# A change to a kernel

A Trainium2 kernel in raw Bass for eight cores. Each change is traced through the code before it is run; then its result is given, and at the end why.

## The inputs

From the reference program:

~~~python
kernel_name = 'mk_metaformer_d1_conv_nchw384_898b98'
~~~

The reference program's inputs, by name, type and shape, before any split over the cores:

~~~text
x: float32 [4, 384, 64, 64]
L0_conv_ln_w: float32 [96]
L0_conv_ln_b: float32 [96]
L0_conv_w_qkv: float32 [128, 96]
L0_conv_bn1_g: float32 [128]
L0_conv_bn1_b: float32 [128]
L0_conv_bn1_m: float32 [128]
L0_conv_bn1_v: float32 [128]
L0_conv_w_proj: float32 [384, 384]
L0_conv_bn2_g: float32 [384]
L0_conv_bn2_b: float32 [384]
L0_conv_bn2_m: float32 [384]
L0_conv_bn2_v: float32 [384]
L0_ffn_c_fc_1: float32 [1536, 32]
L0_ffn_c_fc_2: float32 [1, 12]
L0_ffn_c_proj_1: float32 [32, 1536]
L0_ffn_c_proj_2: float32 [12, 1]
~~~

## The kernel

This version passes the check below. Parts that the changes do not touch are left out, as marked.

~~~python
from contextlib import ExitStack
from itertools import chain
import numpy as np
import concourse.bass as bass
from concourse import mybir
F32, F16, BF16 = mybir.dt.float32, mybir.dt.float16, mybir.dt.bfloat16
ALU = mybir.AluOpType
ACT = mybir.ActivationFunctionType
AX = mybir.AxisListType
ds = bass.ds
B, C, H, W = 4, 384, 64, 64
N = H * W
CORES = 8
SHARES = CORES // B
OWN = N // SHARES
P = 128
PD, QK = 96, 16
QKV = 2 * QK + PD
KT = C // P
CH = 512
NCH = N // CH
NG = OWN // CH
TPC = CH // P
SKIP = C - PD
NT = N // P
DFF, DR, DB = 1536, 32, 12
JT = DFF // P
NSTK = 6 * QK
NROW = NSTK + 3
VP = 2 * PD + 2
VN = 2 * PD + 1
KPU = 2
NU = NT // KPU
UW = KPU * CH
RING = 4
LN_IN_EPS, LN_ATTN_EPS, LN_FFN_EPS, BN_EPS = 1e-6, 1e-5, 1e-5, 1e-5
F16_TOP = 2.0 ** 14
SKIP_SCALE = 2.0 ** 9
U_SCALE = 2.0 ** 9
W_TOP = 2.0 ** 12
TINY = 1e-30
SCALE = QK ** -0.5
EXP_SHIFT = 10 / SCALE
POOL_LOW = tuple(i for i in range(NU) if i not in (2, 7, 12))
DVE_HIGH = (2, 7)
DVE_LOW = tuple(i for i in range(NU) if i not in POOL_LOW)
ACT_HIGH = tuple(i for i in range(NU) if i not in DVE_HIGH)
NMX = TPC * NCH
LEAD = 3
SKIP_AT = (1, 3, 4, 7)
assert len(SKIP_AT) == NG
MAX_AT = [2, 0, 3, 3, 2, 2, 0, 3, 3, 3, 1, 0, 3, 3, 2, 2]
MAX_ROWS_AT = 11
FINISH_AT = (3, 5, 8, 13, 14)
LAST_FINISH_AT = (3, 5, 8, 10, 11)
assert len(FINISH_AT) == TPC + 1
MAX_EARLY = sum(MAX_AT[MAX_ROWS_AT:])
assert sum(MAX_AT) == NMX
N_QKV_LOADS, N_LOADS = 4, 14
TERMS = 3 * KT
PRODUCTS_AHEAD = (6, 6, 6, 0)
PRODUCTS_AT = [5] * 6 + [2] * 2 + [5, 5, 4, 3] + [2] * 6 + [3] * 6 + [3] * 3
assert sum(PRODUCTS_AHEAD) + sum(PRODUCTS_AT) == (NG - 1) * TPC * TERMS
DOWN_AFTER, Z_COPY_AFTER, Z_TURN_AFTER, LAST_TURN_AT = 6, 15, 19, (8, 10, 11)
EARLY_TURNS = {0: (0, 0, 5), 1: (0, 1, 4), 2: (0, 2, 5), 3: (1, 0, 4), 4: (1, 1, 5), 5: (1, 2, 4)}
EARLY_PRODUCTS, PRODUCTS_FROM = 6, 6
EARLY_OUT = (8, 9, 11, 12)
NORMALISE_AT, SPLIT_AT = 13, 15
WP_SCALED_AT, WP_HIGH_AT, WP_LOW_AT = (0, 4), (0, 8), (2, 13)
FC_HIGH_AT, FC_LOW_AT, FOLD_AT, SHIFT_AT = (1, 6), (2, 15), (3, 2), (3, 5)
MXC = NMX + 2
UP_BANKS = (0, 1, 2)
Z_BANK = 3
TILE_BANKS = (4, 5, 7)
TURN_BANK = 6
Z_AT = CH // 2
RESULTS_POOL = ((0, 1, 2, 3), (0, 1, 2, 3), (), (3,))
RESULTS_DVE = ((), (), (0, 1, 2, 3), (0, 1, 2))
LAST_STORES = (0, 3, 1, 2)
FIRST_MAX_BANKS = (4, 5, 6)
ROW_BANK, SET_UP_BANK = 3, 7
def first_max_bank(c, t):
    return FIRST_MAX_BANKS[(c * TPC + t) % len(FIRST_MAX_BANKS)]
def tile_bank(q, t):
    return TILE_BANKS[t % 2] if q == 0 else TILE_BANKS[((q - 1) * TPC + t) % len(TILE_BANKS)]
def u_bank(q):
    return Z_BANK if q == 0 else TURN_BANK
def max_tiles_at(i):
    first = sum(MAX_AT[MAX_ROWS_AT:i]) if i >= MAX_ROWS_AT else MAX_EARLY + sum(MAX_AT[:i])
    return range(first, first + MAX_AT[i])
def build(nc, A):
    ctx = ExitStack()
    with ctx:
        def sb(name, shape, dt=F32):
            return ctx.enter_context(nc.sbuf_tensor(name, shape, dt))
        def sem(name):
            return ctx.enter_context(nc.semaphore(name))
# ... lines 98 to 104 left out
        bias_qkv = sb("bias_qkv", [P, QKV])
# ... lines 106 to 120 left out
        ks = sb("ks", [P, N], BF16)
        qs = sb("qs", [P, OWN], BF16)
        vs = sb("vs", [P, NT, VP], F16)
        xm_hi = sb("xm_hi", [P, NG * TPC, C], F16)
        xm_lo = sb("xm_lo", [P, NG * TPC, C], F16)
        xtok = sb("xtok", [P, NCH, TPC, C])
        wide = sb("wide", [P, N])
# ... lines 128 to 133 left out
        p32 = pool32[:, 0:RING * UW].rearrange("p (r n) -> p r n", r=RING)
        p_hi = pool32[:, 4096:6144].bitcast(F16).rearrange("p (r n) -> p r n", r=RING)
        p_lo = pool32[:, 6144:8192].bitcast(F16).rearrange("p (r n) -> p r n", r=RING)
# ... lines 137 to 139 left out
        qkvf = sb("qkvf", [P, 2, TPC, QKV])
# ... lines 141 to 148 left out
        skip_s = sb("skip_s", [P, 2, TPC])
        skip_b = sb("skip_b", [P, 2, TPC])
        mxp = sb("mxp", [P, TPC, NCH])
        nm = sb("nm", [P, TPC])
        nmr = sb("nmr", [P, TPC])
        nms = sb("nms", [P, TPC, 3], BF16)
        acs = sb("acs", [P, TPC, VP])
        attn = sb("attn", [P, TPC, PD])
        rsum = sb("rsum", [P, TPC])
        cst = sb("cst", [P, 2, TPC, 6])
        cmv = sb("cmv", [P, 2, TPC, 2])
# ... lines 160 to 180 left out
        ps = ctx.enter_context(nc.psum_tensor("ps", [P, 8, 512], F32))
        def bank16(b, dt):
            return ps[:, b, :].bitcast(dt)
        w_loaded = sem("w_loaded")
        set_dve = sem("set_dve")
        set_pe = sem("set_pe")
        set_pool = sem("set_pool")
# ... lines 188 to 221 left out
        v_lo = sem("v_lo")
        st_ready = sem("st_ready")
        exp_done = sem("exp_done")
        high_act = sem("high_act")
        high_dve = sem("high_dve")
        low_dve = sem("low_dve")
        low_pool = sem("low_pool")
        pv_done = sem("pv_done")
        mx_ready = sem("mx_ready")
        mx_free = sem("mx_free")
        nm_step = sem("nm_step")
        acs_ready = sem("acs_ready")
        passed = sem("passed")
        post = sem("post")
        xt_ready = sem("xt_ready")
# ... lines 237 to 289 left out
        def _(pe):
            mm = pe.matmul
            def set_up_qkv():
                pe.wait_ge(w1_ready, 1)
                pe.transpose(ps[0:PD, SET_UP_BANK, 0:P], w1, ident[:, :])
                mm(ps[:, ROW_BANK, 0:P], ones[:, :], diag[:, :], start=True, stop=True).then_inc(set_pe, 1)
            def set_up_scales():
                pe.wait_ge(tau_ready, 1)
                for k in range(KT):
                    mm(ps[:, ROW_BANK, k * P:(k + 1) * P], ones[:, :], diag_bn[:, k, :], start=True, stop=True)
                mm(ps[0:PD, SET_UP_BANK, 0:1], ident[:, 2 * QK:], sc[:, 3:4], start=True, stop=True)
                pe.transpose(ps[0:4, SET_UP_BANK, 8:8 + P], tops[:, :], ident[:, :]).then_inc(set_pe, 1)
            def set_up_tops():
                pe.wait_ge(tops_ready, 1)
                mm(ps[:, SET_UP_BANK, 256:260], ones[0:4, :], diag_top, start=True, stop=True).then_inc(set_pe, 1)
# ... lines 305 to 325 left out
            def max_tile(gq, g, idx):
                t, c = divmod(idx, NCH)
                pe.wait_ge(mx_free, gq * MXC + idx + 1)
                mm(ps[:, 4 + idx % 2, :], qs[0:NSTK, ds(g * CH + t * P, P)], ks[0:NSTK, c * CH:(c + 1) * CH],
                   start=True, stop=True).then_inc(mx_ready, 1)
            def first_max_chunk(c):
                pe.wait_ge(stk_copied, c + 1)
                for t in range(TPC):
                    n = c * TPC + t
                    pe.wait_ge(mx_free, n + 3 - len(FIRST_MAX_BANKS))
                    mm(ps[:, first_max_bank(c, t), :], qs[0:NSTK, t * P:(t + 1) * P], ks[0:NSTK, ds(c * CH, CH)],
                       start=True, stop=True).then_inc(mx_ready, 1)
            def max_rows(gq):
                pe.wait_ge(mx_free, gq * MXC + NMX + 1)
                pe.wait_ge(nm_step, (gq + 1) * 6)
                for t in range(TPC):
                    last = pe.transpose(bank16(4, BF16)[0:3, t * P:(t + 1) * P], nms[:, t, :], ident_b[:, :])
                last.then_inc(mx_ready, 1)
            def scores(gq, g, i):
                n = gq * NU + i
                if i == 0:
                    pe.wait_ge(mx_free, (gq + 1) * MXC + 2)
                pe.wait_ge(exp_done, n + 1)
                for h in range(KPU):
                    kt = KPU * i + h
                    last = mm(ps[:, 2 * (i % 2) + h, :], ks[0:NROW, kt * P:(kt + 1) * P], qs[0:NROW, ds(g * CH, CH)],
                              start=True, stop=True)
                last.then_inc(st_ready, 1)
            def values(gq, i, between=None):
                if i in POOL_LOW:
                    pe.wait_ge(low_pool, (gq + 1) * len(POOL_LOW) + (POOL_LOW.index(i) + 1))
                else:
                    pe.wait_ge(low_dve, (gq + 1) * len(DVE_LOW) + (DVE_LOW.index(i) + 1))
                if i == 0 and gq >= 1:
                    pe.wait_ge(acs_ready, gq * 2)
                for h in range(KPU):
                    if h == 1 and between:
                        between()
                    kt = KPU * i + h
                    for t in range(TPC):
                        acc = ps[:, 6 + t // 2, (t % 2) * VP:(t % 2) * VP + VN]
                        at = h * CH + t * P
                        mm(acc, p_hi[:, i % RING, at:at + P], vs[:, kt, 0:VN],
                           start=(kt == 0 and t % 2 == 0), stop=False, skip_group_check=True)
                        last = mm(acc[:, 0:PD + 1], p_lo[:, i % RING, at:at + P], vs[:, kt, 0:PD + 1],
                                  start=False, stop=(kt == NT - 1), skip_group_check=True)
                last.then_inc(pv_done, 1)
            def group(gq, g, left):
                products = project(0)
                for i in range(NU):
                    tiles = list(max_tiles_at(i))
                    if left == 0 and i in EARLY_TURNS:
                        turn_input(*EARLY_TURNS[i])
                    def next_max():
                        if tiles and i < MAX_ROWS_AT and left >= 1:
                            max_tile(gq + 1, g + 1, tiles.pop(0))
                        if tiles and i > MAX_ROWS_AT and left >= 2:
                            max_tile(gq + 2, g + 2, tiles.pop(0))
                    next_max()
                    if i + LEAD < NU:
                        scores(gq, g, i + LEAD)
                    elif left >= 1:
                        scores(gq + 1, g + 1, i + LEAD - NU)
                    next_max()
                    if left == 0 and i == NU - 1:
                        pe.wait_ge(exp_done, NG * NU + 2)
                        for k in range(KT):
                            turn_input(2, k, UP_BANKS[k])
                    values(gq, i, next_max)
                    if left == 0 and i >= PRODUCTS_FROM:
                        for _ in range(EARLY_PRODUCTS):
                            next(products, None)
                    if i == MAX_ROWS_AT and left >= 1:
                        max_rows(gq + 1)
            def turn_input(q, k, bank):
                if k == 0:
                    pe.wait_ge(post, (q + 1) * 6)
                    pe.wait_ge(skip_lo, q + 1)
                if q <= 1 and q * KT + k >= 2:
                    pe.wait_ge(xt_copied, q * KT + k - 1)
                if q == NG - 1:
                    pe.wait_ge(acs_ready, NG * 2)
                    pe.wait_ge(xt_copied, q * KT + k)
                bk = bank16(bank, F16)
                for part, src in ((0, xm_hi), (1, xm_lo)):
                    for t in range(TPC):
                        last = pe.transpose(bk[:, part * CH + t * P:part * CH + (t + 1) * P],
                                            src[:, q * TPC + t, k * P:(k + 1) * P], ident_h[:, :])
                last.then_inc(xt_ready, 1)
            def project(q):
                terms = [(part, k, w) for k in range(KT) for part, w in ((0, wp_hi), (0, wp_lo), (1, wp_hi))]
                for t in range(TPC):
                    bk = ps[:, tile_bank(q, t), 0:C]
                    for n, (part, k, w) in enumerate(terms):
                        if n == 0:
                            pe.wait_ge(xt_copied, (q + 1) * KT)
                            if q == 0:
                                pe.wait_ge(wp_ready, 1)
                            if q == 0 and t < 2:
                                pe.wait_ge(xt_copied, 2 * KT)
                            elif q == 1 and t == 2:
                                pe.wait_ge(acs_ready, NG * 2)
                            elif q == 0 or q == 1 and t < 2:
                                pe.wait_ge(x1_ready, q * TPC + t - 1)
                            else:
                                pe.wait_ge(x1_ready, q * TPC + t + 1 - len(TILE_BANKS))
                        last = mm(bk, xc[q % 2][:, k, part, t * P:(t + 1) * P], w[:, k, :], start=(n == 0), stop=(n == TERMS - 1))
                        if n == TERMS - 1:
                            last.then_inc(y_ready, 1)
                        yield
# ... lines 436 to 468 left out
            def phase_c():
                products = chain(*(project(q) for q in range(1, NG)))
                for n in range(NG * JT + Z_TURN_AFTER - JT + 1):
                    q, j = divmod(n, JT)
                    if j == 0 and q < NG:
                        turn_u(q)
                        for _ in range(PRODUCTS_AHEAD[q]):
                            next(products)
                    if q < NG:
                        up(q, j)
                    if n in LAST_TURN_AT:
                        turn_input(NG - 1, LAST_TURN_AT.index(n), TURN_BANK)
                    if n < len(PRODUCTS_AT):
                        for _ in range(PRODUCTS_AT[n]):
                            next(products)
                    done, step = divmod(n - DOWN_AFTER, 4)
                    if step == 0 and 0 <= done < NG * JT // 4:
                        down(*divmod(done, JT // 4))
                    if n >= Z_TURN_AFTER and (n - Z_TURN_AFTER) % JT == 0:
                        turn_z((n - Z_TURN_AFTER) // JT)
# ... lines 489 to 513 left out
        def _(act):
# ... lines 515 to 575 left out
            def exponentials(gq, i):
                n = gq * NU + i
                scores = ps[:, 2 * (i % 2):2 * (i % 2) + 2, :]
                act.wait_ge(st_ready, n + 1)
                if i in ACT_HIGH:
                    act.wait_ge(pv_done, n + 1)
                    act.activation(p_hi[:, i % RING, :].rearrange("p (h n) -> p h n", h=KPU), scores, ACT.Exp,
                                   scale=SCALE).then_inc(high_act, 1)
                j = (i - RING) % NU
                if j in POOL_LOW:
                    act.wait_ge(low_pool, (gq + (1 if i >= RING else 0)) * len(POOL_LOW) + (POOL_LOW.index(j) + 1))
                else:
                    act.wait_ge(low_dve, (gq + (1 if i >= RING else 0)) * len(DVE_LOW) + (DVE_LOW.index(j) + 1))
                act.activation(p32[:, i % RING, :].rearrange("p (h n) -> p h n", h=KPU), scores, ACT.Exp,
                               scale=SCALE).then_inc(exp_done, 1)
            def group(g):
                for i in range(NU):
                    exponentials(g, i)
                    if (g, i) == WP_HIGH_AT:
                        act.wait_ge(wp_scaled, 1)
                        act.activation(wp_hi[:, :, :], wp_raw[:, :, :], ACT.Copy, scale=top[:, 5:6]).then_inc(wp_high, 1)
                    if (g, i) == FC_HIGH_AT:
                        act.activation(fc1[:, :], fc_raw[0:3 * DR, :], ACT.Copy, scale=top[0:3 * DR, 7:8]).then_inc(fc_high, 1)
            def gelu(q, j):
                n = q * JT + j
                act.wait_ge(h_ready, n + 1)
                if q >= 1 and j % 4 == 0:
                    act.wait_ge(down_done, (q - 1) * (JT // 4) + j // 4 + 1)
                act.activation(gel[:, j, :], ps[:, UP_BANKS[n % len(UP_BANKS)], :], ACT.Gelu, scale=gelu_scale[:, 0:1]).then_inc(g_ready, 1)
            def copy_z(q):
                act.wait_ge(down_done, (q + 1) * (JT // 4))
                if q >= 1:
                    act.wait_ge(zt_ready, q)
                act.activation(zs[:, :], ps[:, Z_BANK, :], ACT.Copy).then_inc(z_copied, 1)
            def copy_turned(q, k, bank):
                act.wait_ge(xt_ready, q * KT + k + 1)
                act.activation(xc[q % 2][:, k, :, :].rearrange("p a n -> p (a n)"), bank16(bank, F16),
                               ACT.Copy).then_inc(xt_copied, 1)
            def phase_c():
                for k in range(KT):
                    copy_turned(2, k, UP_BANKS[k])
                for n in range(NG * JT + Z_COPY_AFTER - JT + 1):
                    q, j = divmod(n, JT)
                    if q < NG:
                        gelu(q, j)
                    if n in LAST_TURN_AT:
                        copy_turned(NG - 1, LAST_TURN_AT.index(n), TURN_BANK)
                    if n >= Z_COPY_AFTER and (n - Z_COPY_AFTER) % JT == 0:
                        copy_z((n - Z_COPY_AFTER) // JT)
            def copy_row():
                act.wait_ge(set_pe, 2)
                act.activation(binv_row[:, :], ps[:, ROW_BANK, 0:C], ACT.Copy).then_inc(row_copied, 1)
# ... lines 628 to 647 left out
        def _(v):
# ... lines 649 to 652 left out
            def link(ins):
                steps[0] += 1
                ins.then_inc(set_dve, 1)
                v.wait_ge(set_dve, steps[0])
            def set_up_identities():
                link(v.tensor_copy(ident_h[:, :], ident[:, :]))
                link(v.tensor_copy(ident_b[:, :], ident[:, :]))
            link(v.memset(ones[:, :], 1.0))
            link(v.memset(expo[:, :], -0.5))
            link(v.memset(stk[:, :, :, NSTK:NROW], 1.0))
            link(v.memset(vs[:, :, PD:PD + 1], 1.0))
            def center_qkv():
                v.wait_ge(qkv_loaded, 16 * N_QKV_LOADS)
                link(v.tensor_scalar(bvar[:, 0:1], bn1[:, 3:4], BN_EPS, None, ALU.add))
                v.sem_inc(bn_var_ready, 1)
                v.tensor_tensor(w1, raw_qkv[:, :], ln[:, 0:PD], ALU.mult)
                link(v.tensor_tensor(junk, raw_qkv[:, :], ln[:, PD:], ALU.mult))
                v.tensor_reduce(sc[:, 1:2], w1, AX.X, ALU.add)
                link(v.tensor_reduce(sc[:, 0:1], junk, AX.X, ALU.add))
                v.tensor_scalar(sc[:, 1:2], sc[:, 1:2], 1.0 / PD, None, ALU.mult)
                link(v.tensor_tensor(sc[:, 0:1], sc[:, 0:1], bn1[:, 2:3], ALU.subtract))
                link(v.tensor_scalar(w1, w1, sc[:, 1:2], None, ALU.subtract))
                link(v.tensor_reduce(sc[:, 2:3], w1, AX.X, ALU.max, apply_absolute_value=True))
# ... lines 676 to 727 left out
            def late_set_up(at):
                if at == WP_SCALED_AT:
                    for k in range(KT):
                        last = v.scalar_tensor_tensor(wp_raw[:, k, :], wp_raw[:, k, :], col_scale[:, k:k + 1], binv_row[:, :],
                                                      ALU.mult, ALU.mult)
                    last.then_inc(wp_scaled, 1)
                if at == WP_LOW_AT:
                    v.wait_ge(wp_high, 1)
                    v.scalar_tensor_tensor(wp_lo[:, :, :], wp_raw[:, :, :], top[:, 5:6], wp_hi[:, :, :],
                                           ALU.mult, ALU.subtract).then_inc(wp_ready, 1)
                if at == FC_LOW_AT:
                    v.wait_ge(fc_high, 1)
                    v.scalar_tensor_tensor(fc1[DR:2 * DR, :], fc_raw[DR:2 * DR, :], top[DR:2 * DR, 7:8], fc1[DR:2 * DR, :],
                                           ALU.mult, ALU.subtract).then_inc(wp_ready, 1)
                if at == FOLD_AT:
                    link(v.tensor_reduce(sc[:, 7:8], fold[:, :], AX.X, ALU.max, apply_absolute_value=True))
                    link(v.tensor_scalar(sc[:, 8:9], sc[:, 7:8], TINY, 1.0 / U_SCALE, ALU.max, ALU.mult))
                    link(v.reciprocal(sc[:, 9:10], sc[:, 8:9]))
                    link(v.tensor_scalar(fold[:, :], fold[:, :], sc[:, 9:10], None, ALU.mult))
                    v.tensor_tensor(gelu_scale[:, :], top[:, 6:7], sc[:, 8:9], ALU.mult).then_inc(wp_ready, 1)
                if at == SHIFT_AT:
                    v.wait_ge(shift_step, 1)
                    v.wait_ge(skip_f, 1)
                    v.tensor_tensor(xtok[:, 0, :, :], xtok[:, 0, :, :],
                                    shift_row[:, :].unsqueeze(1).to_broadcast([P, TPC, C]), ALU.add).then_inc(residual_ready, 1)
# ... lines 753 to 769 left out
            def input_variance(j):
                v.wait_ge(a_stat, j * 2 + 2)
                if j >= 2:
                    v.wait_ge(a_rstd, j - 1)
                v.tensor_scalar(var[:, j % 2, 0, :], mv[:, j, :, 0, 1], LN_IN_EPS, None, ALU.add).then_inc(a_eps, 1)
            def attention_variance(j):
                v.wait_ge(a_eps, j + 1)
                v.scalar_tensor_tensor(var[:, j % 2, 1, :], var[:, j % 2, 0, :], LN_ATTN_EPS, mv[:, j, :, 1, 1],
                                       ALU.mult, ALU.add).then_inc(a_var, 1)
# ... lines 779 to 808 left out
            def max_tile(gq, idx):
                t, c = divmod(idx, NCH)
                v.wait_ge(mx_ready, gq * (NMX + 1) + idx + 1)
                v.tensor_reduce(mxp[:, t, c:c + 1], ps[:, 4 + idx % 2, :], AX.X, ALU.max).then_inc(mx_free, 1)
            def first_max(c, t):
                v.wait_ge(mx_ready, c * TPC + t + 1)
                v.tensor_reduce(mxp[:, t, c:c + 1], ps[:, first_max_bank(c, t), :], AX.X, ALU.max).then_inc(mx_free, 1)
            def max_parts(gq):
                v.wait_ge(mx_free, gq * MXC + NMX + 2)
                v.tensor_reduce(nmr[:, :], mxp[:, :, :], AX.X, ALU.max, negate=True).then_inc(nm_step, 1)
                v.wait_ge(nm_step, gq * 6 + 1)
                v.tensor_scalar(nm[:, :], nmr[:, :], EXP_SHIFT, None, ALU.add).then_inc(nm_step, 1)
                v.wait_ge(nm_step, gq * 6 + 2)
                v.tensor_copy(nms[:, :, 0], nm[:, :]).then_inc(nm_step, 1)
                v.wait_ge(nm_step, gq * 6 + 3)
                v.tensor_tensor(nmr[:, :], nm[:, :], nms[:, :, 0], ALU.subtract).then_inc(nm_step, 1)
                v.wait_ge(nm_step, gq * 6 + 4)
                v.tensor_copy(nms[:, :, 1], nmr[:, :]).then_inc(nm_step, 1)
                v.wait_ge(nm_step, gq * 6 + 5)
                v.tensor_tensor(nms[:, :, 2], nmr[:, :], nms[:, :, 1], ALU.subtract).then_inc(nm_step, 1)
            def max_rows(gq, g):
                v.wait_ge(mx_ready, (gq + 1) * (NMX + 1))
                v.tensor_copy(qs[NSTK:NROW, ds(g * CH, CH)], bank16(4, BF16)[0:3, 0:CH]).then_inc(mx_free, 2)
            def high_low(gq, i):
                n = gq * NU + i
                if i in DVE_HIGH:
                    v.wait_ge(exp_done, n + 3)
                    v.wait_ge(pv_done, n + 1)
                    v.tensor_copy(p_hi[:, i % RING, :], p32[:, i % RING, :]).then_inc(high_dve, 1)
                if i in DVE_LOW:
                    if i in DVE_HIGH:
                        v.wait_ge(high_dve, gq * len(DVE_HIGH) + (DVE_HIGH.index(i) + 1))
                    else:
                        v.wait_ge(high_act, gq * len(ACT_HIGH) + (ACT_HIGH.index(i) + 1))
                        v.wait_ge(exp_done, n + 3)
                    v.tensor_tensor(p_lo[:, i % RING, :], p32[:, i % RING, :], p_hi[:, i % RING, :],
                                    ALU.subtract).then_inc(low_dve, 1)
            def take_accumulators(gq):
                v.wait_ge(pv_done, (gq + 1) * NU + RING)
                for h in range(2):
                    v.tensor_copy(acs[:, 2 * h:2 * h + 2, 0:VN],
                                  ps[:, 6 + h, 0:2 * VP].rearrange("p (t n) -> p t n", t=2)[:, :, 0:VN]
                                  ).then_inc(acs_ready, 1)
            def finish_group(gq, g, step):
                at = ds(g * TPC, TPC)
                if step == 0:
                    v.wait_ge(acs_ready, (gq + 1) * 2)
                    v.reciprocal(rsum[:, :], acs[:, :, PD]).then_inc(post, 1)
                    v.tensor_tensor(attn[:, :, :], acs[:, :, 0:PD], acs[:, :, PD + 1:VN], ALU.add).then_inc(post, 1)
                if step == 1:
                    v.wait_ge(post, gq * 6 + 2)
                    v.tensor_tensor(attn[:, :, :], attn[:, :, :],
                                    rsum[:, :].unsqueeze(2).to_broadcast([P, TPC, PD]), ALU.mult).then_inc(post, 1)
                if step == 2:
                    v.wait_ge(post, gq * 6 + 3)
                    v.tensor_tensor(attn[:, :, :], attn[:, :, :],
                                    bias_qkv[:, 2 * QK:].unsqueeze(1).to_broadcast([P, TPC, PD]), ALU.add).then_inc(post, 1)
                if step == 3:
                    v.wait_ge(post, gq * 6 + 4)
                    v.tensor_scalar(xm_hi[:, at, 0:PD], attn[:, :, :], 0.0, None, ALU.max).then_inc(post, 1)
                if step == 4:
                    v.wait_ge(post, gq * 6 + 5)
                    v.scalar_tensor_tensor(xm_lo[:, at, 0:PD], attn[:, :, :], 0.0, xm_hi[:, at, 0:PD],
                                           ALU.max, ALU.subtract).then_inc(post, 1)
            def group(gq, g, first, left):
                for i in range(NU):
                    if i == 0 and not first:
                        take_accumulators(gq - 1)
                    for idx in max_tiles_at(i):
                        if i < MAX_ROWS_AT and left >= 1:
                            max_tile(gq + 1, idx)
                        if i > MAX_ROWS_AT and left >= 2:
                            max_tile(gq + 2, idx)
                    if i == MAX_ROWS_AT - 1 and left >= 1:
                        max_parts(gq + 1)
                    if i + 1 < NU:
                        high_low(gq, i + 1)
                    elif left >= 1:
                        high_low(gq + 1, 0)
                    if i == MAX_ROWS_AT and left >= 1:
                        max_rows(gq + 1, g + 1)
                    finish_at = FINISH_AT if left else LAST_FINISH_AT
                    if i in finish_at and not first:
                        finish_group(gq - 1, g - 1, finish_at.index(i))
                    late_set_up((g, i))
                    if left == 0 and i - 1 in EARLY_TURNS:
                        copy_turned(*EARLY_TURNS[i - 1])
                    if left == 0 and i in EARLY_OUT:
                        residual(0, EARLY_OUT.index(i))
                    if left == 0 and i == NORMALISE_AT:
                        normalise(0)
                    if left == 0 and i == SPLIT_AT:
                        split_u(0)
            def copy_turned(q, k, bank):
                v.wait_ge(xt_ready, q * KT + k + 1)
                v.tensor_copy(xc[q % 2][:, k, :, :].rearrange("p a n -> p (a n)"),
                              bank16(bank, F16)).then_inc(xt_copied, 1)
# ... lines 906 to 917 left out
            def tile_moments(q, t):
                v.wait_ge(c_stat, q * TPC + t + 1)
                v.sem_inc(passed, 1)
                v.bn_aggr(cmv[:, q % 2, t, :], cst[:, q % 2, t, :]).then_inc(c_moments, 1)
# ... lines 922 to 928 left out
            def normalise(q):
                tile_moments(q, TPC - 1)
                v.wait_ge(c_moments, (q + 1) * TPC)
                v.tensor_scalar(cvar[:, q % 2, :], cmv[:, q % 2, :, 1], LN_FFN_EPS, None, ALU.add).then_inc(c_var, 1)
                fold_tile(q, TPC - 1)
# ... lines 934 to 945 left out
            def copy_u(q):
                v.wait_ge(ut_ready, q + 1)
                v.tensor_copy(uc[:, q % 2, :], bank16(u_bank(q), F16)[0:3 * DR, 0:CH]).then_inc(ut_copied, 1)
            def copy_zt(q):
                v.wait_ge(zt_ready, q + 1)
                if q >= 2:
                    v.wait_ge(out_pool, sum(len(r) for r in RESULTS_POOL[:q - 1]))
                v.tensor_copy(ztok[:, q % 2, :, :].rearrange("p t a -> p (t a)"),
                              ps[:, TURN_BANK, Z_AT:Z_AT + TPC * DR]).then_inc(zt_copied, 1)
            def results(q):
# ... lines 956 to 961 left out
                for n in range(len(tiles) + 1):
# ... lines 963 to 967 left out
                    if 1 <= n:
                        t = tiles[n - 1]
                        v.wait_ge(spread_dve, before + n)
                        v.tensor_tensor(xtok[:, q, t, :], cent[:, t, :], xtok[:, q, t, :], ALU.add).then_inc(out_dve, 1)
            def phase_c():
                copy_u(0)
                take_accumulators(NG - 1)
                for step in range(TPC + 1):
                    finish_group(NG - 1, NG - 1, step)
                for q in range(1, NG):
                    for t in range(TPC):
                        residual(q, t)
                        if t == 0 and q >= 2:
                            copy_u(q - 1)
                    normalise(q)
                    if q >= 2:
                        copy_zt(q - 2)
                    split_u(q)
                copy_u(NG - 1)
                for q in range(NG - 2, NG):
                    copy_zt(q)
                    results(q)
            def phase_b():
                max_parts(0)
                max_rows(0, 0)
                for idx in range(MAX_EARLY):
                    max_tile(1, idx)
                high_low(0, 0)
                for g in range(NG):
                    group(g, g, g == 0, min(2, NG - 1 - g))
            center_qkv()
# ... lines 999 to 1036 left out
        def _(g):
            g.sem_inc(low_pool, len(POOL_LOW))
            def root(out, of, powers):
                return g.tensor_tensor(out, of, powers, ALU.pow)
            def rstd_a(j):
                g.wait_ge(a_var, j + 1)
                root(rstd[:, j, :, :].rearrange("p a t -> p (a t)"), var[:, j % 2, :, :].rearrange("p a t -> p (a t)"),
                     expo[:, :]).then_inc(a_rstd, 1)
            def split_qk(j):
# ... lines 1046 to 1050 left out
                g.wait_ge(qk_split, 3 * j + 2)
                g.tensor_tensor(parts[:, s, :, 2, :], rest[:, s, :, :], parts[:, s, :, 1, :], ALU.subtract).then_inc(qk_split, 1)
            def low_v(j):
                tiles = ds(j * TPC, TPC)
                g.wait_ge(v_hi, j + 1)
                g.tensor_tensor(vs[:, tiles, PD + 1:VN], qkvf[:, j % 2, :, 2 * QK:], vs[:, tiles, 0:PD],
                                ALU.subtract).then_inc(v_lo, 1)
            def low_skip(j):
                tiles = ds(j * TPC, TPC)
                g.wait_ge(skip_hi, j + 1)
                g.tensor_tensor(xm_lo[:, tiles, PD:C], skip[:, j % 2, :, :], xm_hi[:, tiles, PD:C],
                                ALU.subtract).then_inc(skip_lo, 1)
            def shift_residual(q):
                g.wait_ge(shift_step, 1)
                g.wait_ge(skip_f, q + 1)
                g.tensor_tensor(xtok[:, q, :, :], xtok[:, q, :, :],
                                shift_row[:, :].unsqueeze(1).to_broadcast([P, TPC, C]), ALU.add).then_inc(residual_ready, 1)
            def results(q):
# ... lines 1069 to 1075 left out
                for n, t in enumerate(RESULTS_POOL[q]):
                    g.wait_ge(spread_pool, before + n + 1)
                    g.tensor_tensor(xtok[:, q, t, :], spread[:, t, :], xtok[:, q, t, :], ALU.add).then_inc(out_pool, 1)
            def rstd_c(q, s):
                g.wait_ge(c_var, q + 1)
                g.tensor_tensor(crstd[:, s, :], cvar[:, s, :], expo[:, 0:TPC], ALU.pow).then_inc(c_rstd, 1)
            def low_parts(gq):
                for i in POOL_LOW:
                    if i in DVE_HIGH:
                        g.wait_ge(high_dve, gq * len(DVE_HIGH) + (DVE_HIGH.index(i) + 1))
                    else:
                        g.wait_ge(high_act, gq * len(ACT_HIGH) + (ACT_HIGH.index(i) + 1))
                    g.wait_ge(exp_done, gq * NU + i + 3)
                    g.tensor_tensor(p_lo[:, i % RING, :], p32[:, i % RING, :], p_hi[:, i % RING, :],
                                    ALU.subtract).then_inc(low_pool, 1)
            g.wait_ge(bn_var_ready, 1)
            root(binv[:, 0:1], bvar[:, 0:1], expo[:, 0:1]).then_inc(set_pool, 1)
# ... lines 1093 to 1129 left out
_WEIGHTS = {"L0_conv_ln_w": "ln_w", "L0_conv_ln_b": "ln_b", "L0_conv_w_qkv": "w_qkv",
# ... lines 1131 to 1134 left out
def shape_constants():
    return {"ident": np.eye(P, dtype=np.float32), "sum_parts": np.tile(np.eye(DR, dtype=np.float32), (P // DR, 1))}
def kernel(**inputs):
# ... lines 1138 to 1150 left out
    for core in range(CORES):
# ... lines 1152 to 1156 left out
    aps = {key[3:]: nc.dram_tensor(key, a.shape, mybir.dt.from_np(a.dtype), kind="ExternalInput").ap()
           for key, a in in_maps[0].items()}
    aps["out"] = nc.dram_tensor("out_0", (OWN, C), F32, kind="ExternalOutput").ap()
# ... lines 1160 to 1162 left out
    for core in range(CORES):
# ... lines 1164 to 1167 left out
~~~

## The check

Each version is built for the chip and then run in the instruction-level simulator with its race detector on. The run must end, and the outputs must be finite and agree with the reference within bounds. A version can fail by a data race, a semaphore race, a deadlock, NaN or inf, wrong values, a read of memory that it has not written, or a refusal by the build. The simulator fills memory that was never written with NaN and refuses most reads of bytes that still belong to an earlier tile.

## Change 1, to the kernel above

~~~diff
--- before.py
+++ after.py
@@ -41,19 +41,19 @@
 TINY = 1e-30
 SCALE = QK ** -0.5
 EXP_SHIFT = 10 / SCALE
-POOL_LOW = tuple(i for i in range(NU) if i not in (2, 7, 12))
-DVE_HIGH = (2, 7)
-DVE_LOW = tuple(i for i in range(NU) if i not in POOL_LOW)
-ACT_HIGH = tuple(i for i in range(NU) if i not in DVE_HIGH)
+FULL = (5, 13)
+DVE_LOW = (1, 9)
+POOL_LOW = tuple(i for i in range(NU) if i not in FULL + DVE_LOW)
+ACT_HIGH = tuple(i for i in range(NU) if i not in FULL)
+FULL_TILES = [KPU * i + h for i in FULL for h in range(KPU)]
 NMX = TPC * NCH
 LEAD = 3
 SKIP_AT = (1, 3, 4, 7)
 assert len(SKIP_AT) == NG
-MAX_AT = [2, 0, 3, 3, 2, 2, 0, 3, 3, 3, 1, 0, 3, 3, 2, 2]
+MAX_AT = [1, 2, 2, 2, 2, 2, 2, 2, 1, 3, 2, 0, 3, 3, 3, 2]
 MAX_ROWS_AT = 11
-FINISH_AT = (3, 5, 8, 13, 14)
-LAST_FINISH_AT = (3, 5, 8, 10, 11)
-assert len(FINISH_AT) == TPC + 1
+FINISH_AT = (3, 5, 6)
+FINISH_STEPS = 4
 MAX_EARLY = sum(MAX_AT[MAX_ROWS_AT:])
 assert sum(MAX_AT) == NMX
 N_QKV_LOADS, N_LOADS = 4, 14
@@ -85,6 +85,9 @@
     return TILE_BANKS[t % 2] if q == 0 else TILE_BANKS[((q - 1) * TPC + t) % len(TILE_BANKS)]
 def u_bank(q):
     return Z_BANK if q == 0 else TURN_BANK
+def acc_bank(g):
+    return 7 - g % 2
+SHIFT_COL = 400
 def max_tiles_at(i):
     first = sum(MAX_AT[MAX_ROWS_AT:i]) if i >= MAX_ROWS_AT else MAX_EARLY + sum(MAX_AT[:i])
     return range(first, first + MAX_AT[i])
@@ -121,6 +124,7 @@
         ks = sb("ks", [P, N], BF16)
         qs = sb("qs", [P, OWN], BF16)
         vs = sb("vs", [P, NT, VP], F16)
+        vf = sb("vf", [P, len(FULL_TILES), PD + 1])
         xm_hi = sb("xm_hi", [P, NG * TPC, C], F16)
         xm_lo = sb("xm_lo", [P, NG * TPC, C], F16)
         xtok = sb("xtok", [P, NCH, TPC, C])
@@ -149,11 +153,7 @@
         skip_s = sb("skip_s", [P, 2, TPC])
         skip_b = sb("skip_b", [P, 2, TPC])
         mxp = sb("mxp", [P, TPC, NCH])
-        nm = sb("nm", [P, TPC])
-        nmr = sb("nmr", [P, TPC])
         nms = sb("nms", [P, TPC, 3], BF16)
-        acs = sb("acs", [P, TPC, VP])
-        attn = sb("attn", [P, TPC, PD])
         rsum = sb("rsum", [P, TPC])
         cst = sb("cst", [P, 2, TPC, 6])
         cmv = sb("cmv", [P, 2, TPC, 2])
@@ -181,6 +181,12 @@
         ps = ctx.enter_context(nc.psum_tensor("ps", [P, 8, 512], F32))
         def bank16(b, dt):
             return ps[:, b, :].bitcast(dt)
+        def acc_tile(g, t):
+            return ps[:, acc_bank(g), t * (PD + 1):(t + 1) * (PD + 1)]
+        def acc_values(g):
+            return ps[:, acc_bank(g), 0:TPC * (PD + 1)].rearrange("p (t n) -> p t n", t=TPC)
+        def shift_of(g, n):
+            return ps[:, acc_bank(g), SHIFT_COL + n * TPC:SHIFT_COL + (n + 1) * TPC]
         w_loaded = sem("w_loaded")
         set_dve = sem("set_dve")
         set_pe = sem("set_pe")
@@ -223,14 +229,12 @@
         st_ready = sem("st_ready")
         exp_done = sem("exp_done")
         high_act = sem("high_act")
-        high_dve = sem("high_dve")
         low_dve = sem("low_dve")
         low_pool = sem("low_pool")
         pv_done = sem("pv_done")
         mx_ready = sem("mx_ready")
         mx_free = sem("mx_free")
         nm_step = sem("nm_step")
-        acs_ready = sem("acs_ready")
         passed = sem("passed")
         post = sem("post")
         xt_ready = sem("xt_ready")
@@ -337,7 +341,7 @@
                        start=True, stop=True).then_inc(mx_ready, 1)
             def max_rows(gq):
                 pe.wait_ge(mx_free, gq * MXC + NMX + 1)
-                pe.wait_ge(nm_step, (gq + 1) * 6)
+                pe.wait_ge(nm_step, (gq + 1) * 5)
                 for t in range(TPC):
                     last = pe.transpose(bank16(4, BF16)[0:3, t * P:(t + 1) * P], nms[:, t, :], ident_b[:, :])
                 last.then_inc(mx_ready, 1)
@@ -346,6 +350,8 @@
                 if i == 0:
                     pe.wait_ge(mx_free, (gq + 1) * MXC + 2)
                 pe.wait_ge(exp_done, n + 1)
+                if (i - 2) % NU in DVE_LOW:
+                    pe.wait_ge(low_dve, (gq + (1 if i >= 2 else 0)) * len(DVE_LOW) + DVE_LOW.index((i - 2) % NU) + 1)
                 for h in range(KPU):
                     kt = KPU * i + h
                     last = mm(ps[:, 2 * (i % 2) + h, :], ks[0:NROW, kt * P:(kt + 1) * P], qs[0:NROW, ds(g * CH, CH)],
@@ -354,21 +360,30 @@
             def values(gq, i, between=None):
                 if i in POOL_LOW:
                     pe.wait_ge(low_pool, (gq + 1) * len(POOL_LOW) + (POOL_LOW.index(i) + 1))
+                elif i in DVE_LOW:
+                    pe.wait_ge(low_dve, (gq + 1) * len(DVE_LOW) + (DVE_LOW.index(i) + 1))
                 else:
-                    pe.wait_ge(low_dve, (gq + 1) * len(DVE_LOW) + (DVE_LOW.index(i) + 1))
-                if i == 0 and gq >= 1:
-                    pe.wait_ge(acs_ready, gq * 2)
+                    pe.wait_ge(exp_done, gq * NU + i + 3)
+                if i == 0 and gq >= 2:
+                    pe.wait_ge(post, (gq - 1) * FINISH_STEPS)
                 for h in range(KPU):
                     if h == 1 and between:
                         between()
                     kt = KPU * i + h
                     for t in range(TPC):
-                        acc = ps[:, 6 + t // 2, (t % 2) * VP:(t % 2) * VP + VN]
+                        acc = acc_tile(gq, t)
                         at = h * CH + t * P
-                        mm(acc, p_hi[:, i % RING, at:at + P], vs[:, kt, 0:VN],
-                           start=(kt == 0 and t % 2 == 0), stop=False, skip_group_check=True)
-                        last = mm(acc[:, 0:PD + 1], p_lo[:, i % RING, at:at + P], vs[:, kt, 0:PD + 1],
-                                  start=False, stop=(kt == NT - 1), skip_group_check=True)
+                        first, final = kt == 0 and t == 0, kt == NT - 1
+                        if i in FULL:
+                            last = mm(acc, p32[:, i % RING, at:at + P], vf[:, FULL_TILES.index(kt), :],
+                                      start=first, stop=final, skip_group_check=True)
+                        else:
+                            mm(acc, p_hi[:, i % RING, at:at + P], vs[:, kt, 0:PD + 1],
+                               start=first, stop=False, skip_group_check=True)
+                            mm(acc[:, 0:PD], p_hi[:, i % RING, at:at + P], vs[:, kt, PD + 1:VN],
+                               start=False, stop=False, skip_group_check=True)
+                            last = mm(acc, p_lo[:, i % RING, at:at + P], vs[:, kt, 0:PD + 1],
+                                      start=False, stop=final, skip_group_check=True)
                 last.then_inc(pv_done, 1)
             def group(gq, g, left):
                 products = project(0)
@@ -399,12 +414,11 @@
                         max_rows(gq + 1)
             def turn_input(q, k, bank):
                 if k == 0:
-                    pe.wait_ge(post, (q + 1) * 6)
+                    pe.wait_ge(post, (q + 1) * FINISH_STEPS)
                     pe.wait_ge(skip_lo, q + 1)
                 if q <= 1 and q * KT + k >= 2:
                     pe.wait_ge(xt_copied, q * KT + k - 1)
                 if q == NG - 1:
-                    pe.wait_ge(acs_ready, NG * 2)
                     pe.wait_ge(xt_copied, q * KT + k)
                 bk = bank16(bank, F16)
                 for part, src in ((0, xm_hi), (1, xm_lo)):
@@ -424,7 +438,7 @@
                             if q == 0 and t < 2:
                                 pe.wait_ge(xt_copied, 2 * KT)
                             elif q == 1 and t == 2:
-                                pe.wait_ge(acs_ready, NG * 2)
+                                pe.wait_ge(post, (NG - 1) * FINISH_STEPS)
                             elif q == 0 or q == 1 and t < 2:
                                 pe.wait_ge(x1_ready, q * TPC + t - 1)
                             else:
@@ -577,17 +591,20 @@
                 n = gq * NU + i
                 scores = ps[:, 2 * (i % 2):2 * (i % 2) + 2, :]
                 act.wait_ge(st_ready, n + 1)
+                if i in ACT_HIGH or (i - RING) % NU in FULL:
+                    act.wait_ge(pv_done, n + 1)
                 if i in ACT_HIGH:
-                    act.wait_ge(pv_done, n + 1)
                     act.activation(p_hi[:, i % RING, :].rearrange("p (h n) -> p h n", h=KPU), scores, ACT.Exp,
                                    scale=SCALE).then_inc(high_act, 1)
                 j = (i - RING) % NU
                 if j in POOL_LOW:
                     act.wait_ge(low_pool, (gq + (1 if i >= RING else 0)) * len(POOL_LOW) + (POOL_LOW.index(j) + 1))
+                if i in DVE_LOW:
+                    act.wait_ge(high_act, gq * len(ACT_HIGH) + ACT_HIGH.index(i) + 1)
+                    act.activation(scores, scores, ACT.Exp, scale=SCALE).then_inc(exp_done, 1)
                 else:
-                    act.wait_ge(low_dve, (gq + (1 if i >= RING else 0)) * len(DVE_LOW) + (DVE_LOW.index(j) + 1))
-                act.activation(p32[:, i % RING, :].rearrange("p (h n) -> p h n", h=KPU), scores, ACT.Exp,
-                               scale=SCALE).then_inc(exp_done, 1)
+                    act.activation(p32[:, i % RING, :].rearrange("p (h n) -> p h n", h=KPU), scores, ACT.Exp,
+                                   scale=SCALE).then_inc(exp_done, 1)
             def group(g):
                 for i in range(NU):
                     exponentials(g, i)
@@ -661,6 +678,7 @@
             link(v.memset(expo[:, :], -0.5))
             link(v.memset(stk[:, :, :, NSTK:NROW], 1.0))
             link(v.memset(vs[:, :, PD:PD + 1], 1.0))
+            link(v.memset(vf[:, :, PD:PD + 1], 1.0))
             def center_qkv():
                 v.wait_ge(qkv_loaded, 16 * N_QKV_LOADS)
                 link(v.tensor_scalar(bvar[:, 0:1], bn1[:, 3:4], BN_EPS, None, ALU.add))
@@ -815,65 +833,47 @@
                 v.tensor_reduce(mxp[:, t, c:c + 1], ps[:, first_max_bank(c, t), :], AX.X, ALU.max).then_inc(mx_free, 1)
             def max_parts(gq):
                 v.wait_ge(mx_free, gq * MXC + NMX + 2)
-                v.tensor_reduce(nmr[:, :], mxp[:, :, :], AX.X, ALU.max, negate=True).then_inc(nm_step, 1)
-                v.wait_ge(nm_step, gq * 6 + 1)
-                v.tensor_scalar(nm[:, :], nmr[:, :], EXP_SHIFT, None, ALU.add).then_inc(nm_step, 1)
-                v.wait_ge(nm_step, gq * 6 + 2)
-                v.tensor_copy(nms[:, :, 0], nm[:, :]).then_inc(nm_step, 1)
-                v.wait_ge(nm_step, gq * 6 + 3)
-                v.tensor_tensor(nmr[:, :], nm[:, :], nms[:, :, 0], ALU.subtract).then_inc(nm_step, 1)
-                v.wait_ge(nm_step, gq * 6 + 4)
-                v.tensor_copy(nms[:, :, 1], nmr[:, :]).then_inc(nm_step, 1)
-                v.wait_ge(nm_step, gq * 6 + 5)
-                v.tensor_tensor(nms[:, :, 2], nmr[:, :], nms[:, :, 1], ALU.subtract).then_inc(nm_step, 1)
+                shift, shift_rest = shift_of(gq, 0), shift_of(gq, 1)
+                v.tensor_reduce(shift, mxp[:, :, :], AX.X, ALU.max, negate=True).then_inc(nm_step, 1)
+                v.wait_ge(nm_step, gq * 5 + 1)
+                v.tensor_scalar(nms[:, :, 0], shift, EXP_SHIFT, None, ALU.add).then_inc(nm_step, 1)
+                v.wait_ge(nm_step, gq * 5 + 2)
+                v.scalar_tensor_tensor(shift_rest, shift, EXP_SHIFT, nms[:, :, 0], ALU.add, ALU.subtract).then_inc(nm_step, 1)
+                v.wait_ge(nm_step, gq * 5 + 3)
+                v.tensor_copy(nms[:, :, 1], shift_rest).then_inc(nm_step, 1)
+                v.wait_ge(nm_step, gq * 5 + 4)
+                v.tensor_tensor(nms[:, :, 2], shift_rest, nms[:, :, 1], ALU.subtract).then_inc(nm_step, 1)
             def max_rows(gq, g):
                 v.wait_ge(mx_ready, (gq + 1) * (NMX + 1))
                 v.tensor_copy(qs[NSTK:NROW, ds(g * CH, CH)], bank16(4, BF16)[0:3, 0:CH]).then_inc(mx_free, 2)
-            def high_low(gq, i):
+            def low_parts(gq, i):
                 n = gq * NU + i
-                if i in DVE_HIGH:
+                if i in DVE_LOW:
+                    v.wait_ge(high_act, gq * len(ACT_HIGH) + (ACT_HIGH.index(i) + 1))
                     v.wait_ge(exp_done, n + 3)
-                    v.wait_ge(pv_done, n + 1)
-                    v.tensor_copy(p_hi[:, i % RING, :], p32[:, i % RING, :]).then_inc(high_dve, 1)
-                if i in DVE_LOW:
-                    if i in DVE_HIGH:
-                        v.wait_ge(high_dve, gq * len(DVE_HIGH) + (DVE_HIGH.index(i) + 1))
-                    else:
-                        v.wait_ge(high_act, gq * len(ACT_HIGH) + (ACT_HIGH.index(i) + 1))
-                        v.wait_ge(exp_done, n + 3)
-                    v.tensor_tensor(p_lo[:, i % RING, :], p32[:, i % RING, :], p_hi[:, i % RING, :],
+                    v.tensor_tensor(p_lo[:, i % RING, :].rearrange("p (h n) -> p h n", h=KPU),
+                                    ps[:, 2 * (i % 2):2 * (i % 2) + 2, :],
+                                    p_hi[:, i % RING, :].rearrange("p (h n) -> p h n", h=KPU),
                                     ALU.subtract).then_inc(low_dve, 1)
-            def take_accumulators(gq):
-                v.wait_ge(pv_done, (gq + 1) * NU + RING)
-                for h in range(2):
-                    v.tensor_copy(acs[:, 2 * h:2 * h + 2, 0:VN],
-                                  ps[:, 6 + h, 0:2 * VP].rearrange("p (t n) -> p t n", t=2)[:, :, 0:VN]
-                                  ).then_inc(acs_ready, 1)
             def finish_group(gq, g, step):
                 at = ds(g * TPC, TPC)
                 if step == 0:
-                    v.wait_ge(acs_ready, (gq + 1) * 2)
-                    v.reciprocal(rsum[:, :], acs[:, :, PD]).then_inc(post, 1)
-                    v.tensor_tensor(attn[:, :, :], acs[:, :, 0:PD], acs[:, :, PD + 1:VN], ALU.add).then_inc(post, 1)
+                    v.wait_ge(pv_done, (gq + 1) * NU + RING)
+                    v.reciprocal(rsum[:, :], acc_values(gq)[:, :, PD]).then_inc(post, 1)
+                    v.wait_ge(post, gq * FINISH_STEPS + 1)
+                    for t in range(TPC):
+                        last = v.scalar_tensor_tensor(acc_tile(gq, t)[:, 0:PD], acc_tile(gq, t)[:, 0:PD], rsum[:, t:t + 1],
+                                                      bias_qkv[:, 2 * QK:], ALU.mult, ALU.add)
+                    last.then_inc(post, 1)
                 if step == 1:
-                    v.wait_ge(post, gq * 6 + 2)
-                    v.tensor_tensor(attn[:, :, :], attn[:, :, :],
-                                    rsum[:, :].unsqueeze(2).to_broadcast([P, TPC, PD]), ALU.mult).then_inc(post, 1)
+                    v.wait_ge(post, gq * FINISH_STEPS + 2)
+                    v.tensor_scalar(xm_hi[:, at, 0:PD], acc_values(gq)[:, :, 0:PD], 0.0, None, ALU.max).then_inc(post, 1)
                 if step == 2:
-                    v.wait_ge(post, gq * 6 + 3)
-                    v.tensor_tensor(attn[:, :, :], attn[:, :, :],
-                                    bias_qkv[:, 2 * QK:].unsqueeze(1).to_broadcast([P, TPC, PD]), ALU.add).then_inc(post, 1)
-                if step == 3:
-                    v.wait_ge(post, gq * 6 + 4)
-                    v.tensor_scalar(xm_hi[:, at, 0:PD], attn[:, :, :], 0.0, None, ALU.max).then_inc(post, 1)
-                if step == 4:
-                    v.wait_ge(post, gq * 6 + 5)
-                    v.scalar_tensor_tensor(xm_lo[:, at, 0:PD], attn[:, :, :], 0.0, xm_hi[:, at, 0:PD],
+                    v.wait_ge(post, gq * FINISH_STEPS + 3)
+                    v.scalar_tensor_tensor(xm_lo[:, at, 0:PD], acc_values(gq)[:, :, 0:PD], 0.0, xm_hi[:, at, 0:PD],
                                            ALU.max, ALU.subtract).then_inc(post, 1)
             def group(gq, g, first, left):
                 for i in range(NU):
-                    if i == 0 and not first:
-                        take_accumulators(gq - 1)
                     for idx in max_tiles_at(i):
                         if i < MAX_ROWS_AT and left >= 1:
                             max_tile(gq + 1, idx)
@@ -882,14 +882,13 @@
                     if i == MAX_ROWS_AT - 1 and left >= 1:
                         max_parts(gq + 1)
                     if i + 1 < NU:
-                        high_low(gq, i + 1)
+                        low_parts(gq, i + 1)
                     elif left >= 1:
-                        high_low(gq + 1, 0)
+                        low_parts(gq + 1, 0)
                     if i == MAX_ROWS_AT and left >= 1:
                         max_rows(gq + 1, g + 1)
-                    finish_at = FINISH_AT if left else LAST_FINISH_AT
-                    if i in finish_at and not first:
-                        finish_group(gq - 1, g - 1, finish_at.index(i))
+                    if i in FINISH_AT and not first:
+                        finish_group(gq - 1, g - 1, FINISH_AT.index(i))
                     late_set_up((g, i))
                     if left == 0 and i - 1 in EARLY_TURNS:
                         copy_turned(*EARLY_TURNS[i - 1])
@@ -971,8 +970,7 @@
                         v.tensor_tensor(xtok[:, q, t, :], cent[:, t, :], xtok[:, q, t, :], ALU.add).then_inc(out_dve, 1)
             def phase_c():
                 copy_u(0)
-                take_accumulators(NG - 1)
-                for step in range(TPC + 1):
+                for step in range(len(FINISH_AT)):
                     finish_group(NG - 1, NG - 1, step)
                 for q in range(1, NG):
                     for t in range(TPC):
@@ -992,7 +990,7 @@
                 max_rows(0, 0)
                 for idx in range(MAX_EARLY):
                     max_tile(1, idx)
-                high_low(0, 0)
+                low_parts(0, 0)
                 for g in range(NG):
                     group(g, g, g == 0, min(2, NG - 1 - g))
             center_qkv()
@@ -1053,8 +1051,13 @@
             def low_v(j):
                 tiles = ds(j * TPC, TPC)
                 g.wait_ge(v_hi, j + 1)
-                g.tensor_tensor(vs[:, tiles, PD + 1:VN], qkvf[:, j % 2, :, 2 * QK:], vs[:, tiles, 0:PD],
-                                ALU.subtract).then_inc(v_lo, 1)
+                last = g.tensor_tensor(vs[:, tiles, PD + 1:VN], qkvf[:, j % 2, :, 2 * QK:], vs[:, tiles, 0:PD], ALU.subtract)
+                full = [n for n, kt in enumerate(FULL_TILES) if kt // TPC == j]
+                if full:
+                    at = FULL_TILES[full[0]] % TPC
+                    last = g.tensor_copy(vf[:, full[0]:full[0] + len(full), 0:PD],
+                                         qkvf[:, j % 2, at:at + len(full), 2 * QK:])
+                last.then_inc(v_lo, 1)
             def low_skip(j):
                 tiles = ds(j * TPC, TPC)
                 g.wait_ge(skip_hi, j + 1)
@@ -1081,10 +1084,7 @@
                 g.tensor_tensor(crstd[:, s, :], cvar[:, s, :], expo[:, 0:TPC], ALU.pow).then_inc(c_rstd, 1)
             def low_parts(gq):
                 for i in POOL_LOW:
-                    if i in DVE_HIGH:
-                        g.wait_ge(high_dve, gq * len(DVE_HIGH) + (DVE_HIGH.index(i) + 1))
-                    else:
-                        g.wait_ge(high_act, gq * len(ACT_HIGH) + (ACT_HIGH.index(i) + 1))
+                    g.wait_ge(high_act, gq * len(ACT_HIGH) + (ACT_HIGH.index(i) + 1))
                     g.wait_ge(exp_done, gq * NU + i + 3)
                     g.tensor_tensor(p_lo[:, i % RING, :], p32[:, i % RING, :], p_hi[:, i % RING, :],
                                     ALU.subtract).then_inc(low_pool, 1)
~~~

### Trace

1. Hunks in order.
- Constants: `FULL=(5,13)`, `DVE_LOW=(1,9)`; POOL_LOW becomes the other 12 units, ACT_HIGH 14 units; new MAX_AT, FINISH_AT, FINISH_STEPS=4.
- `acc_bank(g)=7-g%2`, SHIFT_COL=400. New SBUF `vf`; nm, nmr, acs, attn go. PSUM views acc_tile, acc_values, shift_of.
- Semaphores high_dve and acs_ready go.
- PE: max_rows waits 5 per group; scores gains a low_dve wait; values is rewritten; turn_input and project waits move to `post`.
- ACT: DVE_LOW units exponentiate in place in PSUM.
- DVE: vf memset, max_parts through PSUM, low_parts from PSUM, finish_group in PSUM.
- Pool: low_v also fills vf; low_parts waits high_act only.

2. Counts. MAX_AT: 1+2·7=15, +1=16, +3=19, +2=21, +0, then 3+3+3+2=11, so 32=NMX and MAX_EARLY=11. No entry exceeds 3, and `next_max` is called three times per unit, so every tile is issued. max_parts gives five nm_step increments, with waits gq·5+1..+4, and PE waits (gq+1)·5. finish_group gives post: reciprocal 1, last STT 2, xm_hi 3, xm_lo 4; waits +1, +2, +3 fit.

3. PSUM layout. Four tiles of 97 columns take 0..387; the shifts take 400..407 of 512. Does tile t=1 keep its sum with only one start? `first = kt == 0 and t == 0` clears the bank's bits once. Tile 1's first p_hi matmul then meets clear bits over all 97 columns and overwrites; the v_lo matmul on 0:PD and the p_lo matmul add. The Trainium skill's PSUM page names this idiom as sound for disjoint columns. DVE writes into the bank change no bits, and the next start clears them. Unit 0 is not FULL, so the start is on the p_hi branch.

4. Accumulator reuse. Group 2 writes bank 7, last used by group 0. `if i == 0 and gq >= 2: wait post (gq-1)*4` gives 4: group 0 fully finished. For gq=3, 8 covers group 1 in bank 6. Meanwhile finish_group(gq-1) works in the other bank from the one values(gq) fills. max_parts(gq+1) at DVE unit 10 writes the bank of gq-1, after that group's finish at units 3, 5, 6 on the same engine; PE enters that bank only in group gq+1, after max_rows waited for nm_step. No two engines share a bank at once here.

5. Bank 7 at max_parts(0), and bank 6 at max_parts(1). SET_UP_BANK is 7 and first-max banks are 4, 5, 6. max_parts(0) waits for every first-max reduction, behind which lies all earlier PE work in order. Which other phase-A readers use bank 7 is left out (qkv_products, turn_stacks and others); no printed line shows one outliving the first maxima. Bank 6's first-max reads are DVE's own.

6. Score banks with in-place exp. Unit 1 uses banks 2, 3. ACT reads scores into p_hi (high_act), waits for `gq*14+index+1`, overwrites scores, increments exp_done. DVE waits high_act and exp_done n+3, which with the two initial credits implied by `scores` means n+1 exponentials. PE's scores(3), same banks, now waits low_dve (gq+1)·2+1; scores(11) waits (gq+1)·2+2. The initial low_dve credit sits in an unseen line; values' own wait `(gq+1)*len(DVE_LOW)` agrees with len(DVE_LOW). scores(i<2) looks at units 14, 15, outside DVE_LOW. Closed.

7. Could that new wait deadlock? PE at unit 0: next_max issues one tile, then scores(3) blocks until DVE low_parts(1). DVE unit 0 reduces `max_tiles_at(0)`, exactly one, then runs low_parts(1). At unit 8, MAX_AT[8]=1 again: one tile before scores(11). A second tile there would have stalled; there is none. ACT's exp 9 needs pv_done for values(5) and scores(9), issued at PE unit 6; both precede. In the last group DVE reaches unit 8 after copy_turned at units 1..6, whose turns PE issued at 0..5, and low_parts(9) precedes residual(0,0). products at PE unit 9 wait x1_ready 1, which follows. No cycle.

8. Ring slots. FULL and DVE_LOW are exactly the slot-1 units. p32 slot 1 is written at 5 and 13 only and read by PE. Before 13 rewrites it, exponentials(9) waited pv_done for values(5). Before the next 5, exponentials(1) waited for the previous 13. p_hi slot 1: writes at 1 and 9 wait pv_done n+1, which covers values(n-4) and so the older reader. p_lo slot 1: DVE writes after high_act, itself after that pv_done. Slots 0, 2, 3 keep low_pool; unit 0 of group 0 asks 0·12+10, under the credit of 12. What pool32 held earlier is partly unseen.

9. values on FULL: `wait exp_done gq*NU+i+3` means that exp finished. p32 and vf are both F32, 128 columns stationary and 97 moving. FULL_TILES=[10,11,26,27]; low_v at j=2 and j=6 takes at=2, two tiles into vf 0:2 and 2:4, from the same qkvf range the subtraction reads after v_hi. Column PD is memset to 1. The increment moved to the last Pool instruction: each core finishes its share of the first before the second, so completion covers both. The PE wait on v_lo lies in an unseen line, but it already had to guard vs's low half.

10. Operand rules. low_parts takes one PSUM tensor and SBUF p_hi. STT in finish takes the PSUM tile, pointer rsum, SBUF bias. shift_rest takes PSUM shift and SBUF nms. So at most one PSUM tensor input each; PSUM writes are fp32; Pool touches only SBUF. rsum is waited for through post +1. The four in-place STTs are disjoint and the last increments on a FIFO engine.

11. Removed waits. turn_input(3,k) uses bank 6, group 3's accumulator; post 16 at k=0 replaces acs_ready. project q=1, t=2 lands in bank TILE_BANKS[2]=7, group 2's; post 12 covers its finish. turn_u(1) and the Z turns in bank 6 follow turn_input(3,·) at n=8..11. turn_input(2,k) in banks 0..2 still waits for all exponentials, and DVE's read of unit 9 ended before scores(11).

12. Values. The old result was (hi·v_hi+lo·v_hi+hi·v_lo)·rsum+bias; the new sum is the same in one bank, with exact fp32 products for FULL units and the ones column summing p. The shift, shift+40 split in three bf16 parts, keeps its arithmetic. SBUF: vf adds 1552 B, while acs (3104) and attn (1536) leave.

13. Weighing. No fault remains on the printed lines. The riskiest access is DVE's read of exponentials in banks 2, 3, closed by the low_dve wait in `scores` and by the single max tile at units 0 and 8. Residual doubt lies in unseen users of bank 7 in phase A and in pool32 aliasing. The version is expected to pass.

Verdict before the run: it passes the check (chance of passing: 82 in 100).

### Result

The version passed the check. It also gave the right result on a Trainium2 chip.

## Why change 1 passed

A near version failed with a data race:

~~~text
PsumBankConflict: PSUM bank conflict (core 0): DVE WRITE(ps) and the earlier PE WRITE(ps) both use PSUM bank 7, partitions 0-31, and nothing orders them: the earlier instruction is PE instruction #448 and engine DVE is only synchronized with PE instructions through #408.
Prior Instruction I-678 :  PE Matmult out=[dt.float32@ps_set+3584:[[4096, 128], [1, 96]]] in=[dt.float16@vs_set+4559:[[6208, 128], [1, 96]], dt.float16@pool32_set+11776:[[16384, 128], [1, 128]]] start_tensor_calc=False stop_tensor_calc=False tile_size=(128, 128) tile_position=(0, 0) 
[cut]
~~~

From that version to this one:

~~~diff
--- before.py
+++ after.py
@@ -88,5 +88,5 @@
 def acc_bank(g):
     return 7 - g % 2
-SHIFT_BANK, SHIFT_COL = 7, 400
+SHIFT_COL = 400
 def max_tiles_at(i):
     first = sum(MAX_AT[MAX_ROWS_AT:i]) if i >= MAX_ROWS_AT else MAX_EARLY + sum(MAX_AT[:i])
@@ -186,6 +186,6 @@
         def acc_values(g):
             return ps[:, acc_bank(g), 0:TPC * (PD + 1)].rearrange("p (t n) -> p t n", t=TPC)
-        shift = ps[:, SHIFT_BANK, SHIFT_COL:SHIFT_COL + TPC]
-        shift_rest = ps[:, SHIFT_BANK, SHIFT_COL + TPC:SHIFT_COL + 2 * TPC]
+        def shift_of(g, n):
+            return ps[:, acc_bank(g), SHIFT_COL + n * TPC:SHIFT_COL + (n + 1) * TPC]
         w_loaded = sem("w_loaded")
         set_dve = sem("set_dve")
@@ -834,4 +834,5 @@
             def max_parts(gq):
                 v.wait_ge(mx_free, gq * MXC + NMX + 2)
+                shift, shift_rest = shift_of(gq, 0), shift_of(gq, 1)
                 v.tensor_reduce(shift, mxp[:, :, :], AX.X, ALU.max, negate=True).then_inc(nm_step, 1)
                 v.wait_ge(nm_step, gq * 5 + 1)
~~~

The delicate place is where `max_parts` now keeps its temporaries: in PSUM, beside accumulators that PE is filling. `max_parts(gq + 1)` runs at DVE unit 10 of group gq, while `values(gq, ...)` still writes `acc_bank(gq)`. `shift_of(gq, n)` selects `acc_bank` of the group being prepared, the opposite bank. Its former owner, group gq-1, was already closed on DVE by `v.wait_ge(pv_done, (gq + 1) * NU + RING)` in `finish_group`. PE enters it only after `max_rows` has waited for `nm_step`.

The near version fixed `SHIFT_BANK` at 7, the accumulator bank of groups 0 and 2. The message's matmul writes `ps` from 3584, bank 7, tile 0; `vs` offset 4559 = 23·194+97 gives key tile 23, so unit 11. The DVE instruction is cut from the message, but the two versions differ only in where `max_parts` keeps its shifts, so it is one of those writes. The 40 PE instructions from #408 to #448 are the 24 of `values(10)`, the 2 of `scores(14)` and the first 14 of `values(11)`, so #408 is the last maximum tile of unit 10, after which DVE runs `max_parts`. Group 2 would have more than 700 `values` matmuls before it, so this is `max_parts(1)` in group 0. DVE was synchronized with PE only through #408, the matmul is #448. Columns 400 to 407 do not overlap the accumulators' 0 to 387.

The deciding rule, from the message and the Trainium skill's PSUM page, is that two engines need ordering per bank and quadrant, not per address. The near version on a chip: not run.

The trace in hindsight. The forecast was right. Step 4 decided it: `max_parts(gq+1)` "writes the bank of gq-1", after that group's finish, and PE returns only after `nm_step`. Step 13 ranked the score banks as riskier, but the near run failed on the shift bank that step 4 closed. Step 1's "low_parts waits high_act only" is wrong if taken literally: Pool's `low_parts` still waits for `exp_done` as well. Step 5 rested on left-out users of bank 7, step 6 on an unseen `low_dve` credit, step 8 on earlier contents of pool32, step 9 on an unseen `v_lo` wait. The passing run settles these for the simulator. The chip run shows a right result, not the absence of every hazard.

To carry over. When temporaries move into spare columns of a PSUM bank that alternates between groups, check which group's matmuls are filling that bank at the moment another engine writes the temporaries; disjoint columns do not protect.
